# Token phase: a new order of the Scalar engine's work within a chunk (gate activations, taking the mixed output, high-part split) and a matching move of the Vector engine's product step

A Trainium2 kernel in raw Bass, reviewed for correctness before it was run.

## The reference

~~~python
import numpy as np
import jax
import jax.numpy as jnp
def _softmax(x, axis=-1):
    return jax.nn.softmax(x, axis=axis)
def _gelu(x):
    return jax.nn.gelu(x, approximate=True)
def _silu(x):
    return jax.nn.silu(x)
def _sigmoid(x):
    return jax.nn.sigmoid(x)
def _layernorm(x, axis=-1, eps=1e-05):
    m = jnp.mean(x, axis=axis, keepdims=True)
    v = jnp.var(x, axis=axis, keepdims=True)
    return (x - m) / jnp.sqrt(v + eps)
def _scatter_add(tgt, idx, src, axis=0):
    return tgt.at[idx].add(src)
def _segment_sum(src, seg, n):
    return jax.ops.segment_sum(src, seg, n)
kernel_name = 'mk_vit_tower_postln_d1_tok_img256_r4_e53fb5'
def setup_inputs(seed: int=0):
    np.random.seed(seed)
    _w = jnp.asarray
    def _rec_inputs():
        import jax
        import jax.numpy as jnp
        _rk = jax.random.key(seed)
        x = -0.000202321 + 1.00025 * jax.random.normal(jax.random.fold_in(_rk, 1), (4, 64, 56, 56), jnp.float32)
        return x
    x = _rec_inputs()
    def _L0_tok_setup():
        import jax, jax.numpy as jnp
        import numpy as np
        B, C, H, W = (8, 64, 56, 56)
        K = 3
        def _unfold3x3(x):
            b, c, h, w = x.shape
            xp = jnp.pad(x, ((0, 0), (0, 0), (1, 1), (1, 1)))
            patches = jnp.stack([xp[:, :, i:i + h, j:j + w] for i in range(K) for j in range(K)], axis=2)
            return patches.reshape(b, c * K * K, h * w).transpose(0, 2, 1)
        key = jax.random.key(seed)
        ks = jax.random.split(key, 8)
        d = C * K * K
        s1 = 1.0 / np.sqrt(d)
        s2 = 1.0 / np.sqrt(C)
        return {'x': jax.random.normal(ks[0], (B, C, H, W), jnp.float32), 'W1': jax.random.uniform(ks[1], (d, C), jnp.float32, -s1, s1), 'b1': jax.random.uniform(ks[2], (C,), jnp.float32, -s1, s1), 'W2': jax.random.uniform(ks[3], (C, d), jnp.float32, -s2, s2), 'b2': jax.random.uniform(ks[4], (d,), jnp.float32, -s2, s2), 'W3': jax.random.uniform(ks[5], (d, C), jnp.float32, -s1, s1), 'b3': jax.random.uniform(ks[6], (C,), jnp.float32, -s1, s1)}
    _L0_tok_all = _L0_tok_setup()
    _L0_tok_in = {k: v for k, v in _L0_tok_all.items() if k in ('W1', 'b1', 'W2', 'b2', 'W3', 'b3')}
    del _L0_tok_all
    def _L0_attn_setup():
        import jax, jax.numpy as jnp
        import numpy as np
        H = 8
        key = jax.random.key(seed)
        ks = jax.random.split(key, 10)
        B, N, D, E = (1, 1024, 64, 16384)
        s = 0.02
        return {'x': jax.random.normal(ks[0], (B, N, D), jnp.float32), 'edge_index': jax.random.randint(ks[1], (2, E), 0, N, jnp.int32), 'edge_attr': jax.random.normal(ks[2], (E, 3), jnp.float32), 'Wq': jax.random.normal(ks[3], (D, D), jnp.float32) * s, 'bq': jnp.zeros((D,), jnp.float32), 'Wk': jax.random.normal(ks[4], (D, D), jnp.float32) * s, 'bk': jnp.zeros((D,), jnp.float32), 'Wv': jax.random.normal(ks[5], (D, D), jnp.float32) * s, 'bv': jnp.zeros((D,), jnp.float32), 'Wo': jax.random.normal(ks[6], (D, D), jnp.float32) * s, 'bo': jnp.zeros((D,), jnp.float32), 'We': jax.random.normal(ks[7], (3, H), jnp.float32) * s, 'be': jnp.zeros((H,), jnp.float32)}
    _L0_attn_all = _L0_attn_setup()
    _L0_attn_in = {k: v for k, v in _L0_attn_all.items() if k in ('edge_index', 'edge_attr', 'Wq', 'bq', 'Wk', 'bk', 'Wv', 'bv', 'Wo', 'bo', 'We', 'be')}
    del _L0_attn_all
    def _L0_ffn_setup():
        import jax, jax.numpy as jnp
        import numpy as np
        B, S, H, F, E, K = (8, 1024, 64, 128, 16, 2)
        EPS = 1e-05
        key = jax.random.key(seed)
        ks = jax.random.split(key, 9)
        sc = 0.02
        return {'x': jax.random.normal(ks[0], (B, S, H), dtype=jnp.float32), 'gate_w': jax.random.normal(ks[1], (H, E), dtype=jnp.float32) * sc, 'gate_b': jnp.zeros((E,), dtype=jnp.float32), 'w1': jax.random.normal(ks[2], (E, H, F), dtype=jnp.float32) * sc, 'b1': jnp.zeros((E, F), dtype=jnp.float32), 'w2': jax.random.normal(ks[3], (E, F, H), dtype=jnp.float32) * sc, 'b2': jnp.zeros((E, H), dtype=jnp.float32), 'gamma': jnp.ones((H,), dtype=jnp.float32), 'beta': jnp.zeros((H,), dtype=jnp.float32)}
    _L0_ffn_all = _L0_ffn_setup()
    _L0_ffn_in = {k: v for k, v in _L0_ffn_all.items() if k in ('gate_w', 'gate_b', 'w1', 'b1', 'w2', 'b2', 'gamma', 'beta')}
    del _L0_ffn_all
    return {'x': x, 'L0_tok_W1': _L0_tok_in['W1'], 'L0_tok_b1': _L0_tok_in['b1'], 'L0_tok_W2': _L0_tok_in['W2'], 'L0_tok_b2': _L0_tok_in['b2'], 'L0_tok_W3': _L0_tok_in['W3'], 'L0_tok_b3': _L0_tok_in['b3'], 'L0_attn_edge_index': _L0_attn_in['edge_index'], 'L0_attn_edge_attr': _L0_attn_in['edge_attr'], 'L0_attn_Wq': _L0_attn_in['Wq'], 'L0_attn_bq': _L0_attn_in['bq'], 'L0_attn_Wk': _L0_attn_in['Wk'], 'L0_attn_bk': _L0_attn_in['bk'], 'L0_attn_Wv': _L0_attn_in['Wv'], 'L0_attn_bv': _L0_attn_in['bv'], 'L0_attn_Wo': _L0_attn_in['Wo'], 'L0_attn_bo': _L0_attn_in['bo'], 'L0_attn_We': _L0_attn_in['We'], 'L0_attn_be': _L0_attn_in['be'], 'L0_ffn_gate_w': _L0_ffn_in['gate_w'], 'L0_ffn_gate_b': _L0_ffn_in['gate_b'], 'L0_ffn_w1': _L0_ffn_in['w1'], 'L0_ffn_b1': _L0_ffn_in['b1'], 'L0_ffn_w2': _L0_ffn_in['w2'], 'L0_ffn_b2': _L0_ffn_in['b2'], 'L0_ffn_gamma': _L0_ffn_in['gamma'], 'L0_ffn_beta': _L0_ffn_in['beta']}
def reference(x, L0_tok_W1, L0_tok_b1, L0_tok_W2, L0_tok_b2, L0_tok_W3, L0_tok_b3, L0_attn_edge_index, L0_attn_edge_attr, L0_attn_Wq, L0_attn_bq, L0_attn_Wk, L0_attn_bk, L0_attn_Wv, L0_attn_bv, L0_attn_Wo, L0_attn_bo, L0_attn_We, L0_attn_be, L0_ffn_gate_w, L0_ffn_gate_b, L0_ffn_w1, L0_ffn_b1, L0_ffn_w2, L0_ffn_b2, L0_ffn_gamma, L0_ffn_beta):
    import jax
    import jax.numpy as jnp
    def _L0_tok_ref(x, W1, b1, W2, b2, W3, b3):
        import jax, jax.numpy as jnp
        import numpy as np
        B, C, H, W = (8, 64, 56, 56)
        K = 3
        def _unfold3x3(x):
            b, c, h, w = x.shape
            xp = jnp.pad(x, ((0, 0), (0, 0), (1, 1), (1, 1)))
            patches = jnp.stack([xp[:, :, i:i + h, j:j + w] for i in range(K) for j in range(K)], axis=2)
            return patches.reshape(b, c * K * K, h * w).transpose(0, 2, 1)
        t = _unfold3x3(x)
        h1 = jax.nn.relu(jnp.einsum('bld,dc->blc', t, W1) + b1)
        s = jax.nn.sigmoid(jnp.einsum('blc,cd->bld', h1, W2) + b2)
        out = jnp.einsum('bld,dc->blc', t * s, W3) + b3
        return out
    def _L0_attn_ref(x, edge_index, edge_attr, Wq, bq, Wk, bk, Wv, bv, Wo, bo, We, be):
        import jax, jax.numpy as jnp
        import numpy as np
        H = 8
        B, N, D = x.shape
        hd = D // H
        q = (x @ Wq + bq).reshape(B, N, H, hd)
        k = (x @ Wk + bk).reshape(B, N, H, hd)
        v = (x @ Wv + bv).reshape(B, N, H, hd)
        scores = jnp.einsum('bihd,bjhd->bhij', q, k) / jnp.sqrt(jnp.asarray(hd, x.dtype))
        eb = edge_attr @ We + be
        edge_tgt = edge_index[1]
        col_bias = jnp.zeros((H, N), x.dtype).at[:, edge_tgt].set(eb.T)
        scores = scores + col_bias[None, :, None, :]
        attn = jax.nn.softmax(scores, axis=-1)
        out = jnp.einsum('bhij,bjhd->bihd', attn, v).reshape(B, N, D)
        return out @ Wo + bo
    def _L0_ffn_ref(x, gate_w, gate_b, w1, b1, w2, b2, gamma, beta):
        import jax, jax.numpy as jnp
        import numpy as np
        B, S, H, F, E, K = (8, 1024, 64, 128, 16, 2)
        EPS = 1e-05
        gate_logits = x @ gate_w + gate_b
        topk_vals, topk_idx = jax.lax.top_k(gate_logits, K)
        topk_w = jax.nn.softmax(topk_vals, axis=-1)
        h = jax.nn.relu(jnp.einsum('bsh,ehf->bsef', x, w1) + b1)
        expert_out = jnp.einsum('bsef,efh->bseh', h, w2) + b2
        sel = jnp.take_along_axis(expert_out, topk_idx[:, :, :, None], axis=2)
        moe = jnp.sum(topk_w[..., None] * sel, axis=2)
        y = x + moe
        mu = jnp.mean(y, axis=-1, keepdims=True)
        var = jnp.var(y, axis=-1, keepdims=True)
        return (y - mu) / jnp.sqrt(var + EPS) * gamma + beta
    h = _L0_tok_ref(x, L0_tok_W1, L0_tok_b1, L0_tok_W2, L0_tok_b2, L0_tok_W3, L0_tok_b3)
    h = _layernorm(h + _L0_attn_ref(h, L0_attn_edge_index, L0_attn_edge_attr, L0_attn_Wq, L0_attn_bq, L0_attn_Wk, L0_attn_bk, L0_attn_Wv, L0_attn_bv, L0_attn_Wo, L0_attn_bo, L0_attn_We, L0_attn_be), axis=-1)
    h = _layernorm(h + _L0_ffn_ref(h, L0_ffn_gate_w, L0_ffn_gate_b, L0_ffn_w1, L0_ffn_b1, L0_ffn_w2, L0_ffn_b2, L0_ffn_gamma, L0_ffn_beta), axis=-1)
    return h
_drawn_inputs = setup_inputs
def setup_inputs(seed=0):
    import zlib
    import numpy as np
    out = dict(_drawn_inputs(seed))
    spreads = {'L0_attn_bq': (0.0, 0.8),
     'L0_attn_bk': (0.0, 2.0),
     'L0_attn_bv': (0.0, 0.1),
     'L0_attn_bo': (0.0, 0.1),
     'L0_attn_be': (0.0, 2.0),
     'L0_ffn_gate_b': (0.0, 0.1),
     'L0_ffn_b1': (0.0, 0.8),
     'L0_ffn_b2': (0.0, 0.28),
     'L0_ffn_gamma': (1.0, 0.2),
     'L0_ffn_beta': (0.0, 0.1)}
    factors = {'L0_tok_b1': 8.0,
     'L0_attn_edge_attr': 8.0,
     'L0_attn_Wq': 21.641,
     'L0_attn_Wk': 8.0,
     'L0_attn_Wv': 8.0,
     'L0_attn_We': 8.0,
     'L0_ffn_w1': 7.246,
     'L0_ffn_w2': 5.371}
    for name, (base, spread) in spreads.items():
        noise = np.random.default_rng([zlib.crc32(name.encode()), seed]).standard_normal(out[name].shape)
        drawn = base * np.exp(spread * noise) if base else spread * noise
        out[name] = jnp.asarray(drawn.astype(out[name].dtype))
    for name, factor in factors.items():
        out[name] = (out[name] * factor).astype(out[name].dtype)
    return out
~~~

## The kernel before

This version passed the check below.

Parts that the change does not touch are left out, as marked.

~~~python
from contextlib import ExitStack
import numpy as np
import concourse.bass as bass
from concourse import mybir
ALU = mybir.AluOpType
ACT = mybir.ActivationFunctionType
AX = mybir.AxisListType
F32 = mybir.dt.float32
BF16 = mybir.dt.bfloat16
I32 = mybir.dt.int32
U32 = mybir.dt.uint32
B, C, HW, K = 4, 64, 56, 3
N = HW * HW
PADW = HW + 2
H, HD = 8, 8
E_EDGES = 16384
EXP, FF = 16, 128
P = 128
CH = 8 * HW
NCH = N // CH
TM = CH // 4
NT = N // TM
KT = -(-N // P)
NP = KT * P
TAIL = N - (KT - 1) * P
TPC = N - TAIL
TAPS_LO = [0, 1, 2, 6, 8]
TAPS_HI = [3, 4, 5, 7]
NSLOT = len(TAPS_LO)
BIAS_ROW = 9 * HD
SHIFT_ROW = BIAS_ROW + 3
GROUPS = 4
SCORE_LIMIT = 56.0
EPS = 1e-5
KEY_BASE = 63 * P
# ... lines 36 to 44 left out
class Core:
    def __init__(self, nc, io, out, ctx):
        self.nc, self.io, self.out, self.ctx = nc, io, out, ctx
        def keep(name, shape, dt):
            return ctx.enter_context(nc.sbuf_tensor(name, shape, dt))
        def scratch(name, shape, dt):
            return nc.dram_tensor(name, shape, dt, kind="Internal").ap()
# ... lines 52 to 73 left out
def setup_phase(k):
    nc, io = k.nc, k.io
    with ExitStack() as ctx:
        def sb(name, shape, dt):
            return ctx.enter_context(nc.sbuf_tensor(name, shape, dt))
        def sem(name):
            return ctx.enter_context(nc.semaphore(name))
        EC = E_EDGES // P
        PER = 10
        NB = -(-EC // PER)
        W = KT * 2
# ... lines 85 to 112 left out
        ps = [ctx.enter_context(nc.psum_tensor(f"edge_ps{i}", [P, 512], F32)) for i in range(2)]
        pt = [ctx.enter_context(nc.psum_tensor(f"bias_ps{i}", [P, 1024], BF16)) for i in range(4)]
# ... lines 115 to 130 left out
        with nc.Block() as block:
# ... lines 132 to 180 left out
            def _(pe):
                pe.wait_ge(onehot, 1)
                for c in range(EC):
                    g = c // PER
                    if c % PER == 0 and g >= 2:
                        pe.wait_ge(taken, g - 1)
                    o = (c % PER) * W
# ... lines 188 to 197 left out
            def _(dve):
# ... lines 199 to 238 left out
                for a in range(3):
                    w = we[:, a * H:a * H + H].unsqueeze(1).to_broadcast([P, KT, H])
                    x = attr[:, :, a:a + 1].to_broadcast([P, KT, H])
                    step(v.tensor_tensor((term if a else bias)[:], x, w, ALU.mult))
                    if a:
                        step(v.tensor_tensor(bias[:], bias[:], term[:], ALU.add))
# ... lines 245 to 261 left out
def tok_phase(k):
    nc, io = k.nc, k.io
    with ExitStack() as ctx:
        def sb(name, shape, dt):
            return ctx.enter_context(nc.sbuf_tensor(name, shape, dt))
        def bank(name):
            return ctx.enter_context(nc.psum_tensor(name, [P, 512], F32))
        def sem(name):
            return ctx.enter_context(nc.semaphore(name))
# ... lines 271 to 327 left out
        NV = -(-KT // 8)
        LAST = B * NCH - 1
        PIECES = 4 * NCH
# ... lines 331 to 333 left out
        def slot_buf(b, s):
            return (pad_col if s == 3 else pad_row)[b % 2]
        def shifted(b, r, rows):
            at = bass.ds(r + 1, rows)
# ... lines 338 to 341 left out
        def image_chunks(eng, b, chunk):
            first = 2 if b == 0 else 1
            for c in range(first):
                chunk(c, c + b * NCH, min(2, c + b * NCH))
# ... lines 346 to 349 left out
        with nc.Block() as block:
# ... lines 351 to 360 left out
                sp.wait_ge(pad_dve, 2)
                load(1)
                def store(b, c):
                    sp.wait_ge(lo_rdy, c + b * NCH + 2)
                    for i in range(2):
                        sp.dma_start(k.d_qk[:, i, b * C:b * C + C, bass.ds(c * CH, CH)].rearrange("j r n -> r j n"),
                                     part[i * C:i * C + C]).then_inc(stored, 16)
                for b in range(B):
                    with sp.Fori(0, NCH - 2) as c:
                        store(b, c)
                    if b + 2 < B:
                        sp.wait_ge(pad_next, (b + 1) * PIECES)
                        load(b + 2)
                    store(b, NCH - 2)
                    store(b, NCH - 1)
                sp.wait_ge(bown, 1)
                sp.dma_start(kmax[:], amax_b[C:P, :]).then_inc(kmv, 16)
                sp.wait_ge(stored, 16 * 2 * B * NCH + 1)
            @block.gpsimd
            def _(pool):
                pool.sem_inc(lo_rdy, 1)
                nc.gpsimd.memset(pad_row[0][:], 0.0).then_inc(zero_pool, 1)
                nc.gpsimd.memset(pad_row[1][:], 0.0).then_inc(zero_pool, 1)
                nc.gpsimd.memset(pad_col[1][:], 0.0).then_inc(zero_pool, 1)
                pool.wait_ge(zero_pool, 3)
                def low_part(it):
                    pool.wait_ge(stored, it * 32 + 1)
                    pool.wait_ge(mid_rdy, it + 1)
                    nc.gpsimd.tensor_tensor(part[:, 2, :], rest[:], part[:, 1, :], ALU.subtract).then_inc(lo_rdy, 1)
                with pool.Fori(0, B * NCH) as it:
                    low_part(it)
                pool.wait_ge(bone, 1)
                nc.gpsimd.partition_all_reduce(bmx_all[:], bmx[:], C, bass.bass_isa.ReduceOp.max).then_inc(ball, 1)
            @block.tensor
            def _(pe):
                pe.sem_inc(h_sum, 1)
                pe.sem_inc(s_sum, 1)
                pe.sem_inc(qk_sum, 1)
                pe.sem_inc(tm_sum, 1)
                pe.sem_inc(v_sum, 1)
                mm = nc.tensor.matmul
                def hidden(b, c, s):
                    m = mm(p_h1[0:C, 0:CH], k.w1[:, s, :], window(slot_buf(b, s), c, TAPS_LO[s]),
                           start=(s == 0), stop=(s == NSLOT - 1))
                    if s == NSLOT - 1:
                        m.then_inc(h1_sum, 1)
                def gate(it, s):
                    if s == 0:
                        pe.wait_ge(h1_rdy, it + 2)
                    pe.wait_ge(th_rdy, it * NSLOT + max(0, s - 1) + 1)
                    mm(p_s[s % 2][:, 0:CH], k.w2[:, s, :], h1[:], start=True, stop=True).then_inc(s_sum, 1)
                def mix(it, s):
                    if s == 0:
                        pe.wait_ge(h_rdy, it + 1)
                    pe.wait_ge(ts_rdy, it * NSLOT + s + 2)
                    m = mm(p_h[C:P, 0:CH], k.w3[:, s, :], ts[:, s, :], start=(s == 0), stop=(s == NSLOT - 1))
                    if s == NSLOT - 1:
                        m.then_inc(h_sum, 1)
                def products(it):
                    pe.wait_ge(hc_rdy, it + 1)
                    pe.wait_ge(r1_rdy, it + 1)
                    mm(p_qk[:, 0:CH], k.wqk[C:P, :], hT[C:P, :], start=True, stop=True).then_inc(qk_sum, 1)
                    pe.wait_ge(tm_rdy, it + 1)
                    for j in range(4):
                        m = mm(p_tm[0:TM, j * C:j * C + C], hT[C:P, j * TM:j * TM + TM], k.ident[C:P, C:P],
                               start=True, stop=True)
                    m.then_inc(tm_sum, 1)
                pe.wait_ge(pad_act, 2)
                pe.wait_ge(pad_dve, 2)
                for s in range(NSLOT):
                    hidden(0, 0, s)
                for b in range(B):
                    def chunk(c, it, age):
                        last = isinstance(c, int) and c == NCH - 1
                        gate(it, 0)
                        gate(it, 1)
                        for s in range(NSLOT):
                            if s + 2 < NSLOT:
                                gate(it, s + 2)
                            if not last:
                                hidden(b, c + 1, s)
                            elif b + 1 < B:
                                if s == 0:
                                    pe.wait_ge(pad_next, (b + 1) * PIECES)
                                hidden(b + 1, 0, s)
                            mix(it, s)
                        if age:
                            products(it - 1)
                    image_chunks(pe, b, chunk)
                    pe.wait_ge(h_rdy, b * NCH + NCH + 1)
                    for t in range(KT):
                        g = t // 8
                        if t % 8 == 0:
                            pe.wait_ge(v_rdy, b * NV + max(0, g - 1) + 1)
                        m = min(P, N - t * P)
                        i = mm(p_v[g % 2][0:m, (t % 8) * C:(t % 8) * C + C], hTb[C:P, t * P:t * P + m], k.wv[C:P, :],
                               start=True, stop=True)
                        if t % 8 == 7 or t == KT - 1:
                            i.then_inc(v_sum, 1)
                products(LAST)
                pe.wait_ge(bmul, 1)
                pe.wait_ge(const_in, 16)
                mm(p_h1[0:C, 0:B], head_sum[:], bound[:], start=True, stop=True).then_inc(bsum, 1)
            @block.scalar
            def _(act):
                act.sem_inc(h1_rdy, 1)
                act.sem_inc(th_rdy, 1)
                act.sem_inc(h_rdy, 1)
                a = nc.scalar.activation
                act.wait_ge(img_in, 32)
                act.wait_ge(zero_pool, 1)
                for dst, at in shifted(0, 0, HW)[0:2]:
                    a(dst, image[at], ACT.Copy).then_inc(pad_act, 1)
                def take_h(b, c, it):
                    act.wait_ge(h_sum, it + 2)
                    act.wait_ge(qk_sum, it + 1)
                    act.wait_ge(tm_sum, it + 1)
                    act.wait_ge(v_sum, b * NV + 1)
                    a(hT[C:P, :], p_h[C:P, 0:CH], ACT.Identity, bias=k.b3[C:P, :]).then_inc(hc_rdy, 1)
                    a(hTb[C:P, bass.ds(c * CH, CH)], p_h[C:P, 0:CH], ACT.Identity, bias=k.b3[C:P, :]).then_inc(h_rdy, 1)
                def high_part(it):
                    act.wait_ge(qk_sum, it + 2)
                    act.wait_ge(stored, it * 32 + 1)
                    act.wait_ge(am_rdy, it + 1)
                    a(part[:, 0, :], p_qk[:, 0:CH], ACT.Identity, bias=k.bqk[:]).then_inc(hi_rdy, 1)
                for b in range(B):
                    def chunk(c, it, age):
                        act.wait_ge(h1_sum, it + 1)
                        act.wait_ge(s_sum, it * NSLOT + 1)
                        a(h1[:], p_h1[0:C, 0:CH], ACT.Relu, bias=k.b1[:]).then_inc(h1_rdy, 1)
                        if isinstance(c, int) and c == 0:
                            if b:
                                take_h(b - 1, NCH - 1, it - 1)
                        else:
                            take_h(b, c - 1, it - 1)
                        for s in range(NSLOT):
                            act.wait_ge(s_sum, it * NSLOT + s + 2)
                            act.wait_ge(ts_rdy, it * NSLOT + max(0, s - 1) + 1)
                            a(th[:, s % 2, :], p_s[s % 2][:, 0:CH], ACT.Tanh, bias=k.b2[:, s:s + 1],
                              scale=0.5).then_inc(th_rdy, 1)
                            if s == 0 and age == 2:
                                high_part(it - 2)
                    image_chunks(act, b, chunk)
                take_h(B - 1, NCH - 1, LAST)
                high_part(LAST - 1)
                high_part(LAST)
            @block.vector
            def _(dve):
                dve.sem_inc(ts_rdy, 1)
                dve.sem_inc(r1_rdy, 1)
                dve.sem_inc(tm_rdy, 1)
                dve.sem_inc(v_rdy, 1)
                dve.sem_inc(am_rdy, 1)
                v = nc.vector
                v.memset(pad_col[0][:], 0.0).then_inc(zero_dve, 1)
                dve.wait_ge(zero_dve, 1)
                dve.wait_ge(img_in, 32)
                for dst, at in shifted(0, 0, HW)[2:4]:
                    v.tensor_copy(dst, image[at]).then_inc(pad_dve, 1)
                v.memset(k.values[:, :, 0:KT - 1, HD], 1.0).then_inc(ones, 1)
                v.memset(k.values[0:TAIL, :, KT - 1, HD], 1.0).then_inc(ones, 1)
                def take_products(it):
                    dve.wait_ge(tm_sum, it + 2)
                    v.tensor_tensor(k.x_tm[:, bass.ds(it * 4, 4), :], p_tm[0:TM, 0:4 * C].rearrange(
                        "p (t c) -> p t c", c=C), k.bo[:].unsqueeze(1).to_broadcast([TM, 4, C]), ALU.add).then_inc(tm_rdy, 1)
                    dve.wait_ge(hi_rdy, it + 1)
                    dve.wait_ge(lo_rdy, it + 1)
                    v.scalar_tensor_tensor(out=rest[:], in0=p_qk[:, 0:CH], scalar=k.bqk[:], in1=part[:, 0, :],
                                           op0=ALU.add, op1=ALU.subtract).then_inc(r1_rdy, 1)
                    dve.wait_ge(stored, it * 32 + 1)
                    dve.wait_ge(r1_rdy, it + 2)
                    v.tensor_copy(part[:, 1, :], rest[:]).then_inc(mid_rdy, 1)
                    v.tensor_reduce(amax[:, bass.ds(it, 1)], part[:, 0, :], AX.X, ALU.max,
                                    apply_absolute_value=True).then_inc(am_rdy, 1)
                for b in range(B):
                    if b == 0:
                        dve.wait_ge(zero_pool, 3)
                        dve.wait_ge(pad_act, 2)
                        dve.wait_ge(pad_dve, 2)
                    else:
                        dve.wait_ge(pad_next, b * PIECES)
                    if b + 1 < B:
                        dve.wait_ge(img_in, b * 32 + 64)
                        dve.wait_ge(h_sum, b * NCH + 1)
                    def chunk(c, it, age):
                        if b + 1 < B:
                            for dst, at in shifted(b + 1, c * 8, 8):
                                v.tensor_copy(dst, image[at, bass.ds(c * 8, 8), :]).then_inc(pad_next, 1)
                        for s in range(NSLOT):
                            dve.wait_ge(th_rdy, it * NSLOT + s + 2)
                            if s == 0:
                                dve.wait_ge(h_sum, it + 1)
                            v.scalar_tensor_tensor(
                                out=ts[:, s, :].rearrange("p (r c) -> p r c", r=8),
                                in0=th[:, s % 2, :].rearrange("p (r c) -> p r c", r=8), scalar=1.0,
                                in1=window(slot_buf(b, s), c, TAPS_LO[s]), op0=ALU.add,
                                op1=ALU.mult).then_inc(ts_rdy, 1)
                            if s == 1 and age == 2:
                                take_products(it - 2)
                    image_chunks(dve, b, chunk)
                    for g in range(NV):
                        dve.wait_ge(v_sum, b * NV + g + 2)
                        n = min(8, KT - 8 * g)
                        m = P if n == 8 else TAIL
                        out = k.values[0:m, b * H:b * H + H, 8 * g:8 * g + n, 0:HD]
                        bias = k.bv[0:m, :].rearrange("p (h d) -> p h d", d=HD).unsqueeze(2).to_broadcast([m, H, n, HD])
                        v.tensor_tensor(out, p_v[g % 2][0:m, 0:n * C].rearrange("p (t h d) -> p h t d", h=H, d=HD),
                                        bias, ALU.add).then_inc(v_rdy, 1)
                take_products(LAST - 1)
                take_products(LAST)
                dve.wait_ge(am_rdy, B * NCH + 1)
                v.tensor_reduce(amax_b[:], amax[:].rearrange("p (b c) -> p b c", c=NCH), AX.X,
                                ALU.max).then_inc(bown, 1)
                dve.wait_ge(bown, 1)
                dve.wait_ge(kmv, 16)
                v.tensor_tensor(bound[:], amax_b[0:C, :], kmax[:], ALU.mult).then_inc(bmul, 1)
                dve.wait_ge(bsum, 1)
                v.tensor_reduce(bmx[:], p_h1[0:C, 0:B], AX.X, ALU.max).then_inc(bone, 1)
                dve.wait_ge(ball, 1)
                v.tensor_scalar(k.flag[:], bmx_all[0:1, :], SCORE_LIMIT, None, ALU.is_gt).then_inc(flagged, 1)
                dve.wait_ge(flagged, 1)
class Stage:
    LOADS = 8
    def __init__(self, k, ctx, name, n):
        nc = k.nc
        self.k = k
        self.q = [ctx.enter_context(nc.sbuf_tensor(f"{name}_q{i}", [P, NP], BF16)) for i in range(n)]
        self.kk = [ctx.enter_context(nc.sbuf_tensor(f"{name}_k{i}", [P, NP], BF16)) for i in range(n)]
        self.const_in = ctx.enter_context(nc.semaphore(f"{name}_constants"))
        self.cleared = ctx.enter_context(nc.semaphore(f"{name}_cleared"))
    def clear(self):
        for t in self.q + self.kk:
            self.k.nc.gpsimd.memset(t[:], 0.0).then_inc(self.cleared, 1)
    def constants(self, sp):
        sp.wait_ge(self.cleared, 2 * len(self.q))
        for q, kk in zip(self.q, self.kk):
            sp.dma_start(q[BIAS_ROW:SHIFT_ROW, :], self.k.io["c_ones"]).then_inc(self.const_in, 16)
            sp.dma_start(kk[SHIFT_ROW:SHIFT_ROW + 3, :], self.k.io["c_ones"]).then_inc(self.const_in, 16)
    def load(self, sp, i, bh, sem):
        k = self.k
        r = 3 * HD
        for a in range(3):
            src = k.d_qk[a, 0, bass.ds(bh * HD, HD), :].unsqueeze(0).to_broadcast([3, HD, N])
            sp.dma_start(self.q[i][a * r:a * r + r, 0:N], src).then_inc(sem, 16)
            src = k.d_qk[:, 1, bass.ds(bh * HD, HD), :]
            sp.dma_start(self.kk[i][a * r:a * r + r, 0:N], src).then_inc(sem, 16)
        sp.dma_start(self.kk[i][BIAS_ROW:SHIFT_ROW, 0:N],
                     k.d_bias[bass.ds(bh, 1), :, 0:N].rearrange("o a n -> (o a) n")).then_inc(sem, 16)
        sp.dma_start(self.q[i][SHIFT_ROW:SHIFT_ROW + 3, :],
                     k.d_shift[bass.ds(bh, 1)].rearrange("o a n -> (o a) n")).then_inc(sem, 16)
def maximum_phase(k):
    nc = k.nc
    with ExitStack() as ctx:
        def sem(name):
            return ctx.enter_context(nc.semaphore(name))
        def sb(name, shape, dt):
            return ctx.enter_context(nc.sbuf_tensor(name, shape, dt))
        stage = Stage(k, ctx, "max", 1)
        rowmax = sb("row_max", [P, KT], F32)
        parts = sb("shift_parts_tm", [P, 3, KT], BF16)
        rows = sb("shift_rows", [3 * KT, P], BF16)
        scores = ctx.enter_context(nc.psum_tensor("max_scores", [P, NCH, 512], F32))
        turned = ctx.enter_context(nc.psum_tensor("max_turned", [P, 1024], BF16))
        staged = sem("max_staged")
        scored = sem("max_scored")
        reduced = sem("max_reduced")
        split = sem("max_split")
        flipped = sem("max_flipped")
        rowed = sem("max_rowed")
        stored = sem("max_stored")
        one = sem("max_step")
        with nc.Block() as block:
            @block.gpsimd
            def _(pool):
                stage.clear()
            @block.sync
            def _(sp):
                sp.sem_inc(stored, 1)
                stage.constants(sp)
                sp.wait_ge(stage.const_in, 32)
                need = sp.value_load(k.flag[0:1, 0:1], min_val=0, max_val=1)
                with sp.If(need > 0):
                    with sp.Fori(0, B * H) as bh:
                        sp.wait_ge(split, bh + 1)
                        stage.load(sp, 0, bh, staged)
                        sp.wait_ge(rowed, bh + 1)
                        sp.dma_start(k.d_shift[bass.ds(bh, 1)].rearrange("o a (t p) -> (o a t) p", p=P),
                                     rows[:]).then_inc(stored, 16)
                    sp.wait_ge(stored, 16 * B * H + 1)
            @block.tensor
            def _(pe):
                pe.wait_ge(stage.const_in, 32)
                need = pe.value_load(k.flag[0:1, 0:1], min_val=0, max_val=1)
                with pe.If(need > 0):
                    with pe.Fori(0, B * H) as bh:
                        with pe.Fori(0, KT) as t:
                            pe.wait_ge(staged, bh * (16 * Stage.LOADS) + 16 * Stage.LOADS)
                            pe.wait_ge(reduced, bh * KT + t + 1)
                            for c in range(NCH):
                                mm = nc.tensor.matmul(scores[:, c, 0:CH], stage.q[0][:, bass.ds(t * P, P)],
                                                      stage.kk[0][:, c * CH:c * CH + CH], start=True, stop=True)
                            mm.then_inc(scored, 1)
                        pe.wait_ge(split, bh + 2)
                        pe.wait_ge(stage.const_in, 32)
                        nc.tensor.transpose(turned[0:3 * KT, 0:P], parts[:].rearrange("p a t -> p (a t)"),
                                            k.ident_bf[:]).then_inc(flipped, 1)
            @block.vector
            def _(dve):
                dve.sem_inc(split, 1)
                dve.sem_inc(reduced, 1)
                v = nc.vector
                step = Steps(dve, one)
                dve.wait_ge(stage.const_in, 32)
                need = dve.value_load(k.flag[0:1, 0:1], min_val=0, max_val=1)
                with dve.If(need > 0):
                    with dve.Fori(0, B * H) as bh:
                        with dve.Fori(0, KT) as t:
                            dve.wait_ge(scored, bh * KT + t + 1)
                            v.tensor_reduce(rowmax[:, bass.ds(t, 1)], scores[:, :, 0:CH], AX.XY,
                                            ALU.max).then_inc(reduced, 1)
                        dve.wait_ge(reduced, bh * KT + KT + 1)
                        step.loop(bh * 5)
                        step(v.tensor_scalar(rowmax[:], rowmax[:], -1.0, None, ALU.mult))
                        step(v.tensor_copy(parts[:, 0, :], rowmax[:]))
                        step(v.tensor_tensor(rowmax[:], rowmax[:], parts[:, 0, :], ALU.subtract))
                        step(v.tensor_copy(parts[:, 1, :], rowmax[:]))
                        step(v.tensor_tensor(rowmax[:], rowmax[:], parts[:, 1, :], ALU.subtract))
                        v.tensor_copy(parts[:, 2, :], rowmax[:]).then_inc(split, 1)
# ... lines 689 to 691 left out
def attention_phase(k):
    nc = k.nc
    UNIT = 2
    UNITS = (KT - 1) // UNIT
    AHEAD = 3
    RING = 6
    PAIRS = B * H // 2
    TAIL_EXP_AT, TAIL_AT = 2, 6
    BATCHES = (KT - 1) // GROUPS
    SPARE = RING * UNIT // GROUPS
    assert UNITS % AHEAD == 0 and UNITS % RING == 0 and BATCHES * GROUPS == UNITS * UNIT
    def unit_of(g):
        return (g * GROUPS + GROUPS - 1) // UNIT
    def freed_by(u):
        return ((u - RING) * UNIT + UNIT - 1) // GROUPS + 1
    with ExitStack() as ctx:
        def sem(name):
            return ctx.enter_context(nc.semaphore(name))
        def sb(name, shape, dt):
            return ctx.enter_context(nc.sbuf_tensor(name, shape, dt))
        def psum(name, shape):
            return ctx.enter_context(nc.psum_tensor(name, shape, F32))
# ... lines 714 to 733 left out
        with nc.Block() as block:
# ... lines 735 to 767 left out
            def _(pe):
# ... lines 769 to 792 left out
                def chunk(i, c, bh, ahead):
                    it = bh * NCH + c
                    tail_scores(i, c, it)
                    for u in range(UNITS):
                        if u + AHEAD < UNITS:
                            scores(i, c, it, u + AHEAD)
                        else:
                            ahead(u + AHEAD - UNITS)
                        batches = [g for g in range(BATCHES) if unit_of(g) == u]
# ... lines 802 to 857 left out
def project_phase(k):
    nc = k.nc
    SEG = N * H // P
    with ExitStack() as ctx:
        def sem(name):
            return ctx.enter_context(nc.semaphore(name))
        def sb(name, shape, dt):
            return ctx.enter_context(nc.sbuf_tensor(name, shape, dt))
# ... lines 866 to 873 left out
        p_y = [ctx.enter_context(nc.psum_tensor(f"p_y{i}", [P, 2, 512], F32)) for i in range(2)]
# ... lines 875 to 883 left out
        IT = B * NCH // 2
        with nc.Block() as block:
# ... lines 886 to 910 left out
            def _(pool):
                with pool.Fori(0, 2) as b:
                    for c in range(NCH):
                        i = c % 2
                        n = (NCH + 1) // 2 if i == 0 else NCH // 2
                        pool.wait_ge(o_rdy, b * NCH + max(0, c - 1) + 1)
                        pool.wait_ge(num_in[i], b * (n * 160) + (c // 2 + 1) * 160)
                        nc.gpsimd.tensor_tensor(high[i][:], num[i][:, 2, :], num[i][:, 3, :], ALU.add).then_inc(hi_rdy, 1)
            @block.vector
            def _(dve):
# ... lines 921 to 928 left out
                with dve.Fori(0, 2) as b:
                    for c in range(NCH):
                        it = b * NCH + c
                        i = c % 2
                        n = (NCH + 1) // 2 if i == 0 else NCH // 2
                        step.loop(it * 2)
                        dve.wait_ge(num_in[i], b * (n * 160) + (c // 2 + 1) * 160)
# ... lines 936 to 960 left out
class Norm:
    STEPS = 4
    def __init__(self, k, ctx, name):
        nc = k.nc
        self.k = k
        self.sq = [ctx.enter_context(nc.sbuf_tensor(f"{name}_squares{i}", [TM, NT, C], F32)) for i in range(2)]
        self.stat = ctx.enter_context(nc.sbuf_tensor(f"{name}_stats", [TM, 4, B, NT], F32))
        self.eps = ctx.enter_context(nc.sbuf_tensor(f"{name}_eps", [TM, 1], F32))
        self.centred = ctx.enter_context(nc.semaphore(f"{name}_centred"))
        self.squared = ctx.enter_context(nc.semaphore(f"{name}_squared"))
        self.summed = ctx.enter_context(nc.semaphore(f"{name}_summed"))
        self.rooted = ctx.enter_context(nc.semaphore(f"{name}_rooted"))
        self.done = ctx.enter_context(nc.semaphore(f"{name}_done"))
        self.step = Steps(nc.vector, ctx.enter_context(nc.semaphore(f"{name}_step")))
        self.eps_set = ctx.enter_context(nc.semaphore(f"{name}_eps_set"))
# ... lines 976 to 1015 left out
def moe_phase(k):
    nc, io = k.nc, k.io
    x_tm = k.x_tm
    NTA = B * NT
    with ExitStack() as ctx:
        def sem(name):
            return ctx.enter_context(nc.semaphore(name))
        def sb(name, shape, dt):
            return ctx.enter_context(nc.sbuf_tensor(name, shape, dt))
# ... lines 1025 to 1045 left out
        LOADED = 16 * 15
        carrier = sem("wait_carrier")
        with ExitStack() as c1:
            norm = Norm(k, c1, "norm1")
            w1raw = c1.enter_context(nc.sbuf_tensor("w1_raw", [P, EXP, FF], F32))
            w1rest = c1.enter_context(nc.sbuf_tensor("w1_rest", [P, EXP, FF], F32))
            w1part = c1.enter_context(nc.sbuf_tensor("w1_part", [P, 3, EXP, FF], BF16))
            gwraw = c1.enter_context(nc.sbuf_tensor("gw_raw", [P, EXP], F32))
            gwrest = c1.enter_context(nc.sbuf_tensor("gw_rest", [P, EXP], F32))
            gwpart = c1.enter_context(nc.sbuf_tensor("gw_part", [P, 3, EXP], BF16))
            b1raw = c1.enter_context(nc.sbuf_tensor("b1_raw", [EXP, FF], F32))
            b2raw = c1.enter_context(nc.sbuf_tensor("eb2_raw", [3 * EXP, C], F32))
            b2rest = c1.enter_context(nc.sbuf_tensor("b2_rest", [3 * EXP, C], F32))
            pb = c1.enter_context(nc.psum_tensor("p_b1", [P, 512], F32))
            b1_in = c1.enter_context(nc.semaphore("b1_in"))
            b1_flip = c1.enter_context(nc.semaphore("b1_flipped"))
            wsteps = c1.enter_context(nc.semaphore("moe_weight_step"))
# ... lines 1063 to 1102 left out
        with ExitStack() as c2:
            def sb2(name, shape, dt):
                return c2.enter_context(nc.sbuf_tensor(name, shape, dt))
            def sem2(name):
                return c2.enter_context(nc.semaphore(name))
# ... lines 1108 to 1117 left out
            p_x = [c2.enter_context(nc.psum_tensor(f"p_x{i}", [P, 512], F32)) for i in range(2)]
            p_lg = c2.enter_context(nc.psum_tensor("p_logits", [P, 512], F32))
# ... lines 1120 to 1221 left out
        with ExitStack() as c3:
            def sb3(name, shape, dt):
                return c3.enter_context(nc.sbuf_tensor(name, shape, dt))
            def bank(name):
                return c3.enter_context(nc.psum_tensor(name, [P, 512], F32))
            def sem3(name):
                return c3.enter_context(nc.semaphore(name))
# ... lines 1229 to 1241 left out
            p_gt = c3.enter_context(nc.psum_tensor("p_gt", [P, 1024], BF16))
# ... lines 1243 to 1261 left out
            CHUNKS = B * NCH
# ... lines 1263 to 1266 left out
            with nc.Block() as block:
# ... lines 1268 to 1299 left out
                def _(pe):
# ... lines 1301 to 1312 left out
                    def first(it, i, e):
                        at = bass.ds(it * CH, CH)
                        pe.wait_ge(h_rdy, it * EXP + e - (1 if e else 0) + 1)
                        for a, xs in enumerate((x_hm, x_hm, x_hl)):
                            m = mm(p_hid[e % 2][:, 0:CH], w1l[:, a, e, :], xs[:, at], start=(a == 0), stop=(a == 2))
                        m.then_inc(h_sum, 1)
                        if e == 0:
                            pe.wait_ge(g_rdy, it + 2)
                        pe.wait_ge(hg_rdy, it * EXP + e - (1 if e else 0) + 1)
                        mm(p_gb[e % 2][:, 0:CH], sel[:, e, :], gT[i][:], start=True, stop=True).then_inc(b_sum, 1)
                    def biases(it, i):
# ... lines 1324 to 1338 left out
                    def chunk(it, i, has_prev, has_next):
                        for e in range(0, EXP, 2):
# ... lines 1341 to 1348 left out
                            second(it, e)
                            if e == 2 and has_prev:
                                fold_halves(it - 1)
                            if e == 8 and has_next:
                                flip_gates(it + 1)
                    flip_gates(0)
# ... lines 1355 to 1363 left out
                def _(act):
# ... lines 1365 to 1369 left out
                    def take_gates(it, i):
                        act.wait_ge(gflip, it + 2)
                        act.wait_ge(hg_used, (it - 1) * EXP + 1 if not isinstance(it, int) else max(0, it - 1) * EXP + 1)
                        a(gT[i][:], p_gt[0:3 * EXP, 0:CH], ACT.Identity).then_inc(g_rdy, 1)
                    def relu(it, e):
                        act.wait_ge(h_sum, it * EXP + e + 1)
                        act.wait_ge(hg_rdy, it * EXP + e - (1 if e else 0) + 1)
                        a(hid[:, e % 2, :], p_hid[e % 2][:, 0:CH], ACT.Relu, bias=b1t[:, e:e + 1]).then_inc(h_rdy, 1)
                    def take_sums(it):
# ... lines 1379 to 1388 left out
                    def chunk(it, i, prev, prev2, has_next):
                        for e in range(EXP):
                            relu(it, e)
                            if e == 1 and prev:
                                take_sums(it - 1)
                            if e == 4 and prev2:
                                square(1, it - 2)
                            if e == 7 and prev2:
                                root(1, it - 2)
                            if e == 11 and prev:
                                square(0, it - 1)
                            if e == 13 and prev:
                                root(0, it - 1)
                            if e == 11 and has_next:
                                take_gates(it + 1, 1 - i)
                    take_gates(0, 0)
# ... lines 1405 to 1418 left out
                def _(dve):
# ... lines 1420 to 1433 left out
                    def total(n, it):
                        if n == 0:
                            dve.wait_ge(y_rdy, it + 2)
                        else:
                            dve.wait_ge(affine, it * 3 + 3)
                        dve.sem_inc(carrier, 1)
# ... lines 1440 to 1503 left out
def constants():
# ... lines 1505 to 1511 left out
    return {
        "c_ident": np.eye(P, dtype=np.float32),
        "c_index": np.tile(np.arange(P, dtype=np.float32), (P, 1)),
# ... lines 1515 to 1528 left out
def kernel(**inputs):
# ... lines 1530 to 1533 left out
    for name, a in {**inputs, **constants()}.items():
        a = np.ascontiguousarray(a)
        arrays[f"in_{name}"] = a
        io[name] = nc.dram_tensor(f"in_{name}", a.shape, mybir.dt.from_np(a.dtype), kind="ExternalInput").ap()
    out = nc.dram_tensor("out_0", (B, N, C), F32, kind="ExternalOutput").ap()
# ... lines 1539 to 1542 left out
~~~

## The change

The change shortens the path from the hidden activation to the first gate activation in each chunk of the token phase. The Scalar engine now issues the first Tanh straight after the Relu, and takes the previous chunk's mixed output from `p_h` afterwards, while the TensorEngine works on the next gate. The split of the q/k products moves to the third gate slot, on the Scalar and Vector engines alike, so that it falls where both have slack.

~~~diff
--- before.py
+++ after.py
@@ -487,19 +487,20 @@
                     def chunk(c, it, age):
                         act.wait_ge(h1_sum, it + 1)
                         act.wait_ge(s_sum, it * NSLOT + 1)
                         a(h1[:], p_h1[0:C, 0:CH], ACT.Relu, bias=k.b1[:]).then_inc(h1_rdy, 1)
-                        if isinstance(c, int) and c == 0:
-                            if b:
-                                take_h(b - 1, NCH - 1, it - 1)
-                        else:
-                            take_h(b, c - 1, it - 1)
                         for s in range(NSLOT):
                             act.wait_ge(s_sum, it * NSLOT + s + 2)
                             act.wait_ge(ts_rdy, it * NSLOT + max(0, s - 1) + 1)
                             a(th[:, s % 2, :], p_s[s % 2][:, 0:CH], ACT.Tanh, bias=k.b2[:, s:s + 1],
                               scale=0.5).then_inc(th_rdy, 1)
-                            if s == 0 and age == 2:
+                            if s == 0:
+                                if isinstance(c, int) and c == 0:
+                                    if b:
+                                        take_h(b - 1, NCH - 1, it - 1)
+                                else:
+                                    take_h(b, c - 1, it - 1)
+                            if s == 2 and age == 2:
                                 high_part(it - 2)
                     image_chunks(act, b, chunk)
                 take_h(B - 1, NCH - 1, LAST)
                 high_part(LAST - 1)
@@ -554,9 +555,9 @@
                                 out=ts[:, s, :].rearrange("p (r c) -> p r c", r=8),
                                 in0=th[:, s % 2, :].rearrange("p (r c) -> p r c", r=8), scalar=1.0,
                                 in1=window(slot_buf(b, s), c, TAPS_LO[s]), op0=ALU.add,
                                 op1=ALU.mult).then_inc(ts_rdy, 1)
-                            if s == 1 and age == 2:
+                            if s == 2 and age == 2:
                                 take_products(it - 2)
                     image_chunks(dve, b, chunk)
                     for g in range(NV):
                         dve.wait_ge(v_sum, b * NV + g + 2)
~~~

## The check

The check is the build for the chip, then a run in the instruction-level simulator with its race detector on. The run must end, and the outputs must be finite and agree with the reference within bounds. The ways it can end:

A. it passes
B. a data race: two accesses to the same memory (SBUF, PSUM or DRAM) that nothing orders, a PSUM bank conflict among them
C. a semaphore race: a wait that different increments can meet, or an increment or clear that is not ordered with a wait and can change what the wait sees
D. deadlock or hang: instructions wait on each other for ever, whether the build finds the cycle, the simulator stops, or the run times out
E. NaN or inf turns up in an output or on the way
F. wrong values: finite, but they differ from the reference by more than the check allows
G. a read of memory that was never written or still holds another tile's data, or an access out of bounds
H. the build refuses the kernel: no space, an operand or instruction that the hardware rules do not allow, or a check of the builder such as low-precision accumulation
I. the chip stops the program with an error

## The review, before the run

Constants: `CH` = 448, `NCH` = 7, `NSLOT` = 5, `B` = 4, `PIECES` = 28. Only instruction order changes; no operand, shape or increment does.

**Steady state inside an image, chunk `it`.**
- `p_s`: `gate(it, s)` waits for `th_rdy`, so the Tanh of slot s-2 has read its bank before it is rewritten. This is unchanged and safe.
- `th`: each Tanh waits `ts_rdy >= it*5 + max(0, s-1) + 1`, so the half it overwrites has been consumed. Safe.
- `p_h`: `mix(it, 0)` waits `h_rdy >= it+1`, which is `take_h(it-1)`. That step now follows Tanh 0. Besides its `ts_rdy` wait, Tanh 0 needs only `gate(it, 0)`, which PE issues before `mix(it, 0)`. No cycle and no bank conflict.
- `hT`: `take_h(it-1)` waits `qk_sum >= it` and `tm_sum >= it`, so `products(it-2)` has finished reading. Safe.
- `p_qk`, `part`: `high_part(it-2)` follows Tanh 2, and `take_products(it-2)` follows ts 2 and waits `hi_rdy`. From DVE, Tanh 3 needs only ts 0 and 1. `products(it-1)` waits `r1_rdy >= it`, which covers both readers of `p_qk`. Safe.
- `p_h1`: `hidden` for chunk it+1 comes after `gate(it, 0)`, which waited for the Relu. Safe.

**Image boundary.** This is the place that deserves the least trust. After the seven chunks of image b, PE runs `pe.wait_ge(h_rdy, b * NCH + NCH + 1)` before the V matmuls. Only then does it enter image b+1 and issue that image's first gate. The last `take_h` of image b is done by ACT inside chunk 0 of image b+1.

Take b = 0 into b = 1, `it` = 7:
- PE has finished chunk 6 and `products(5)`. `hc_rdy` = 6, `r1_rdy` = 6 and `tm_rdy` = 6 satisfy its waits. It now waits `h_rdy >= 8`.
- `h_rdy` is 1 from the initial increment plus 6 from `take_h` of chunks 0 to 5, so 7. The missing one is `take_h(0, 6, 6)`.
- ACT enters chunk 7. The Relu waits `h1_sum >= 8` (met: `hidden(1, 0, s)` ran in chunk 6) and `s_sum >= 36` (met: 1 + 35). It runs.
- ACT then meets Tanh 0 with `act.wait_ge(s_sum, it * NSLOT + s + 2)`, which is 37. The 37th increment is `gate(7, 0)`, which PE issues only after its V block.
- `take_h(b - 1, NCH - 1, it - 1)` now stands behind that Tanh in ACT's program.

PE waits for ACT's `take_h`, and ACT waits for PE's gate. The Trainium skill, "PSUM — Partial Sum Buffer", describes the ScalarE queue as strict FIFO, so nothing lets `take_h` overtake. Nothing else increments `h_rdy` or `s_sum` in the code shown.

The other engines cannot break it. DVE waits `v_sum >= 2` with the value at 1. Pool waits for `mid_rdy` of chunk 5. SP waits in `store(0, 5)` for `lo_rdy` 7.

In the version before, `take_h` came right after the Relu. The Relu needs only matmuls that PE issues before its V block, so `h_rdy` reached 8.

**What could come first.** The seven chunks of image 0 show no unordered pair above, and nothing new is read uninitialised. The build has no new operand to refuse. Numerics are unchanged, and no output is reached.

Chances: A 2%, B 2%, C 1%, D 93%, E 0%, F 1%, G 0%, H 1%, I 0%.

Forecast: D

## The result

The version deadlocked.

~~~text
DeadlockException: Deadlock detected!
simulate(): machine quiescent with 10 timeline(s) still parked — deadlock:
  core 0 I-1683: parked on SemWait { wait: SyncWait { sync_type: semaphore, id: 123, ant_name: Some("gate_summed"), wait_mode: sem_ge_imm, wait_value: Some(37), wait_reg: None }, receive_overhead_ns: 4 }
  core 0 I-2281: parked on SemWait { wait: SyncWait { sync_type: semaphore, id: 137, ant_name: Some("values_summed"), wait_mode: sem_ge_imm, wait_value: Some(2), wait_reg: None }, receive_overhead_ns: 7 }
  core 0 I-2283: parked on DeviceAcquire { device: Engine { engine: DVE, component: WAIT_STAGE }, role: OTHER, parts: DeviceParts { mask: 65535, mode: 0 } }
  core 0 I-2285: parked on DeviceAcquire { device: Engine { engine: DVE, component: WAIT_STAGE }, role: OTHER, parts: DeviceParts { mask: 65535, mode: 0 } }
  core 0 I-2287: parked on DeviceAcquire { device: Engine { engine: DVE, component: WAIT_STAGE }, role: OTHER, parts: DeviceParts { mask: 65535, mode: 0 } }
  core 0 I-2290: parked on DeviceAcquire { device: Engine { engine: DVE, component: WAIT_STAGE }, role: OTHER, parts: DeviceParts { mask: 65535, mode: 0 } }
  core 0 I-575: parked on SemWait { wait: SyncWait { sync_type: semaphore, id: 133, ant_name: Some("lo_ready"), wait_mode: sem_ge_imm, wait_value: Some(7), wait_reg: None }, receive_overhead_ns: 0 }
  core 0 I-690: parked on SemWait { wait: SyncWait { sync_type: semaphore, id: 132, ant_name: Some("mid_ready"), wait_mode: sem_ge_reg, wait_value: None, wait_reg: Some("Pool_tmp_687") }, receive_overhead_ns: 35 }
  core 0 I-691: parked on DeviceAcquire { device: Engine { engine: Pool, component: WAIT_STAGE }, role: OTHER, parts: DeviceParts { mask: 65535, mode: 0 } }
  core 0 I-902: parked on SemWait { wait: SyncWait { sync_type: semaphore, id: 127, ant_name: Some("h_ready"), wait_mode: sem_ge_imm, wait_value: Some(8), wait_reg: None }, receive_overhead_ns: 12 }
  Core 0: PE waits for ACT, ACT waits for PE.
  The program has branches, so an instruction said to be still to come may never run.
  Core 0: PE is stuck at I-902 (EventSemaphore, just before kernel.py:456): h_ready (Sem127) is 7 and must be >= 8. ACT I-1690 (Activation, kernel.py:480) would add 1, but comes 5 instructions after I-1683, where ACT is stuck; 9 more instructions would add to it.
  Core 0: ACT is stuck at I-1683 (EventSemaphore, just before kernel.py:494): gate_summed (Sem123) is 36 and must be >= 37. PE I-933 (Matmult, kernel.py:411) would add 1, but comes 27 instructions after I-902, where PE is stuck; 44 more instructions would add to it.
[cut]
~~~

## The repair

A later version passed the same check. Against the failing version:

~~~diff
--- before.py
+++ after.py
@@ -479,32 +479,31 @@
                     a(hT[C:P, :], p_h[C:P, 0:CH], ACT.Identity, bias=k.b3[C:P, :]).then_inc(hc_rdy, 1)
                     a(hTb[C:P, bass.ds(c * CH, CH)], p_h[C:P, 0:CH], ACT.Identity, bias=k.b3[C:P, :]).then_inc(h_rdy, 1)
                 def high_part(it):
                     act.wait_ge(qk_sum, it + 2)
                     act.wait_ge(stored, it * 32 + 1)
                     act.wait_ge(am_rdy, it + 1)
                     a(part[:, 0, :], p_qk[:, 0:CH], ACT.Identity, bias=k.bqk[:]).then_inc(hi_rdy, 1)
                 for b in range(B):
                     def chunk(c, it, age):
+                        opens = isinstance(c, int) and c == 0
                         act.wait_ge(h1_sum, it + 1)
                         act.wait_ge(s_sum, it * NSLOT + 1)
                         a(h1[:], p_h1[0:C, 0:CH], ACT.Relu, bias=k.b1[:]).then_inc(h1_rdy, 1)
+                        if opens and b:
+                            take_h(b - 1, NCH - 1, it - 1)
                         for s in range(NSLOT):
                             act.wait_ge(s_sum, it * NSLOT + s + 2)
                             act.wait_ge(ts_rdy, it * NSLOT + max(0, s - 1) + 1)
                             a(th[:, s % 2, :], p_s[s % 2][:, 0:CH], ACT.Tanh, bias=k.b2[:, s:s + 1],
                               scale=0.5).then_inc(th_rdy, 1)
-                            if s == 0:
-                                if isinstance(c, int) and c == 0:
-                                    if b:
-                                        take_h(b - 1, NCH - 1, it - 1)
-                                else:
-                                    take_h(b, c - 1, it - 1)
+                            if s == 0 and not opens:
+                                take_h(b, c - 1, it - 1)
                             if s == 2 and age == 2:
                                 high_part(it - 2)
                     image_chunks(act, b, chunk)
                 take_h(B - 1, NCH - 1, LAST)
                 high_part(LAST - 1)
                 high_part(LAST)
             @block.vector
             def _(dve):
                 dve.sem_inc(ts_rdy, 1)
~~~

## Which parts matter

Each of these was run through the same check:

- only the part of the repair at lines 488 to 488 (from `act.wait_ge(h1_sum, it + 1)`) of the failing version: deadlocked, as before
- the repair without its part at lines 491 to 491 (from `for s in range(NSLOT):`) of the failing version: deadlocked, as before
- the repair without its part at lines 496 to 501 (from `if s == 0:`) of the failing version: failed with a data race ("PsumBankConflict: PSUM bank conflict (core 0): PE WRITE(p_h) and the earlier Activation READ(p_h) both use PSUM bank 3, partitions 64-95, and nothing orders them: the earlier instruction is Activation instruction #67 and engine PE is only synchronized with Activation instructions through #65. Two engines may not access one 2048-byte PSUM bank within the same 32-partition quadrant at the same time, reads included and whether or not their bytes overlap (here partitions 64-127 on Activation and 64-127 on PE): the bank is one single-ported RAM per partition ")

## Why

**The order in the code.** At the end of image 0, PE leaves `image_chunks` and stands at `pe.wait_ge(h_rdy, b * NCH + NCH + 1)`, which is 8 for b = 0. Its V matmuls follow. Only after them does chunk 0 of image 1 begin, where `it` is 7 and the first call is `gate(it, 0)`.

ACT has no such step between images and goes straight on to chunk 0 of image 1. Its order there is now the Relu, then Tanh 0 behind `act.wait_ge(s_sum, it * NSLOT + s + 2)`, then `take_h(b - 1, NCH - 1, it - 1)`.

**The counts.** `h_rdy` starts at 1 and gains one for each `take_h`. Chunks 1 to 6 of image 0 have taken outputs 0 to 5, so it is 7. The increment that makes 8 is the `take_h` of chunk 6, which stands after Tanh 0.

`s_sum` starts at 1 and gains five per chunk, so seven chunks give 36. Tanh 0 wants 7·5 + 0 + 2 = 37, and that increment is `gate(7, 0)`, which stands after PE's V block.

**The cycle.** Each engine's wait therefore precedes the increment the other needs. PE waits for ACT and ACT waits for PE. The tool prints these numbers: "h_ready (Sem127) is 7 and must be >= 8" and "gate_summed (Sem123) is 36 and must be >= 37". `mix(7, 0)` also waits for 8, but it comes after `gate(7, 0)`, so PE is stuck at the V block's wait.

The other parked engines are followers. DVE wants `v_sum` 2, which the first V group would give. SP stands in `store(0, 5)`, wanting `lo_rdy` 7, and Pool waits on `mid_rdy`. DVE would raise `mid_rdy` only later, in image 1.

**The repair.** `if opens and b:` with its `take_h` before the slot loop puts the last take of an image ahead of Tanh 0 again. Only the Relu stands before it, and the Relu needs matmuls that PE issued before its V block. `h_rdy` then reaches 8, so this is a cure and not a silencing.

The condition `if s == 0 and not opens:` is needed as well, because it removes the old call. The runs of parts decide this:
- The definition of `opens` alone changes no order, and it deadlocked.
- Without the early `take_h`, an opening chunk takes nothing. `h_rdy` stays at 7, and the run deadlocked.
- Without the edit to the `s == 0` branch, the opening chunk of each image after the first takes twice. The first take already satisfies `mix`'s `h_rdy` wait, so PE may write `p_h` while the second take reads it. The run failed with a `PsumBankConflict` on `p_h`.

**Lines with no part in it.** The repaired version keeps `take_h` after Tanh 0 inside an image, where PE has no V block between the chunks. It also keeps `high_part` and `take_products` at slot 2. It passed with all three, so these moves are not the fault.

**Not settled.** The failing run stops at the first image boundary. By the code the same order returns at the next two boundaries (not run alone). The semaphore values of the partial run without the early `take_h` are not printed. No timing is shown, so any gain from the new order is unknown.

## On a chip

It would hang on a chip too: both waits are unsatisfiable in program order, and the code shown gives no further increment of `h_rdy` or `s_sum` that stands ahead of them. The Trainium skill, "Debugging Trainium Hangs", lists an unsatisfiable set of semaphore waits as a cause of kernel hangs, which end in an execution timeout. No chip run is shown.

## The review in hindsight

The review was right, and the printed semaphore values match its count. The deciding step was to leave the steady state and line up both engines at the end of image 0. There it noticed that PE "runs `pe.wait_ge(h_rdy, b * NCH + NCH + 1)` before the V matmuls" while the missing `take_h` "now stands behind that Tanh in ACT's program".

Inside an image the new order is sound, and the review said so with reasons. The passing repair, which keeps that order there, bears this out. It also checked why the version before did not hang: the Relu depends only on matmuls that PE issues before its V block. That comparison points straight at the repair.

Its account of the followers (DVE at `v_sum` 2, SP at `lo_rdy` 7, Pool at `mid_rdy`) agrees with the parked list. No step of it is contradicted by the runs.

## What to carry to other kernels

When work is moved later within an engine's loop body, check the first trip after each outer-loop boundary apart from the steady trips. Another engine may do extra work there that needs the moved step first.

For each wait that the moved step now stands behind, find the instruction that meets it and see whether that instruction itself stands, directly or through other engines, behind a wait on the moved step. When a call is given a second place for a special trip, remove it from the old place for that trip: the first copy's increment lets a consumer pass while the second copy may still be reading, as the `p_h` bank conflict showed.
